# A change to a kernel

A Trainium2 kernel in raw Bass. Each change is traced through the code before it is run; then its result is given, and at the end why.

## The inputs

The reference program's inputs, by name, type and shape:

~~~text
x: float32 [6250, 512]
src: int32 [100000]
dst: int32 [100000]
node_vec1: float32 [6250, 1]
L0_gnn_W1: float32 [512, 8]
L0_gnn_b1: float32 [8]
L0_gnn_gamma: float32 [8]
L0_gnn_beta: float32 [8]
L0_gnn_W2: float32 [8, 512]
L0_gnn_b2: float32 [512]
L0_ffn_w_gate: float32 [1408, 512]
L0_ffn_w_up: float32 [1408, 512]
L0_ffn_w_down: float32 [512, 1408]
L1_gnn_alpha: float32 []
L1_gnn_W: float32 [512, 512]
L1_gnn_b: float32 [512]
L1_ffn_switch_w: float32 [16, 512]
L1_ffn_switch_b: float32 [16]
L1_ffn_expert_w: float32 [16, 512, 512]
L1_ffn_expert_b: float32 [16, 512]
~~~

## The kernel

This version passes the check below. Parts that the changes do not touch are left out, as marked.

~~~python
import concourse.bass as bass
from concourse import mybir
from contextlib import ExitStack
F32 = mybir.dt.float32
F32R = mybir.dt.float32r
BF16 = mybir.dt.bfloat16
F16 = mybir.dt.float16
I32 = mybir.dt.int32
I16 = mybir.dt.int16
U32 = mybir.dt.uint32
ALU = mybir.AluOpType
ACT = mybir.ActivationFunctionType
# ... lines 13 to 16 left out
D = 512
DK = D // P
NT = -(-N // P)
# ... lines 20 to 22 left out
EB = 7
EP = 112
C = EB * EP
U = 20
COLS = 4
V = 8
VS = 4
CU = -(-C // U)
CV = C // V
CX = C + U - 1
BY_U = -(-(1 << 16) // U)
assert all(n * BY_U >> 16 == n // U for n in range(C + 2 * U))
Q = 7
CQ = C // Q
BY_Q = -(-(1 << 16) // Q)
assert CQ * Q == C and all(n * BY_Q >> 16 == n // Q for n in range(C))
# ... lines 39 to 49 left out
HT = -(-NT // 2)
assert 4 * M * P <= E and 4 * M % V == 0 and M % MB == 0 and 4 * MB == U
# ... lines 52 to 54 left out
CN = CQ + NT + 1
DX = max(CX, CN * Q)
RING = 4
# ... lines 58 to 62 left out
H = 8
H3 = 3 * H
HX = 32
F = 1408
FB = F // P
NX = 16
CAP = int(1.2 * N / NX)
ET = -(-CAP // P)
XW = D + 4
FIRST = 64
# ... lines 73 to 97 left out
def gather_units(nc, pool, table, srcT, msg, landed, msg_ready, first=0):
    def arrived(u):
        pool.wait_ge(landed[u % 2], ((u - first) // 2 + 1) * V * 16)
        pool.sem_inc(msg_ready, V // VS)
    for u in range(first, CV):
        for c in range(u * V, (u + 1) * V):
            nc.gpsimd.indirect_dma_start(msg[:, c, :], None, table,
# ... lines 105 to 108 left out
UNITS = 1024
def tally(eng, name):
    register = eng.alloc_register(name)
    eng.reg_mov(register, 0)
    return register
def built(nc, eng, register):
    return nc.s_assert_within(eng.snap(register), 0, NT * (CU + 1), skip_runtime_bounds_check_because="counts the units of the tiles")
def tile_range(eng, ranges, t):
    both = eng.value_load(ranges[0:1, ds(t, 1)], min_val=UNITS, max_val=(CU + 1) * UNITS + C - 1)
    return both % UNITS, both // UNITS
def chunk_at(nc, first, b, k, size):
    at = nc.s_assert_within(first + b * U + k, 0, CX - size, skip_runtime_bounds_check_because=
                            "first + units * U <= CX, as block A computes the ranges")
    return ds(at, size)
def build_unit(nc, dve, c0, units, units_done, dstT, first, numbers, rel, onehot, msg, rest, mstage, split, related, ready, used, msg_ready):
    with dve.Fori(0, units) as b:
        n = built(nc, dve, units_done)
        dve.wait_ge(msg_ready, (c0 + (U + VS - 1)) // VS + b * (U // VS))
        dve.wait_ge(used, n + 1)
        at = chunk_at(nc, c0, b, 0, U)
        hi, mid, lo = (mstage[:, :, j * H:(j + 1) * H] for j in range(3))
        nc.vector.tensor_copy(hi, msg[:, at, :]).then_inc(split, 1)
        dve.wait_ge(split, n * 3 + 1)
        nc.vector.tensor_tensor(rest[:], msg[:, at, :], hi, ALU.subtract).then_inc(split, 1)
        dve.wait_ge(split, n * 3 + 2)
        nc.vector.tensor_copy(mid, rest[:]).then_inc(split, 1)
        dve.wait_ge(split, n * 3 + 3)
        nc.vector.tensor_tensor(lo, rest[:], mid, ALU.subtract)
        nc.vector.tensor_scalar(rel, dstT[:, at], first, None, ALU.subtract).then_inc(related, 1)
        dve.wait_ge(related, n + 1)
        full = (P, U // 2, P, 2)
        nc.vector.tensor_tensor(onehot, bc(numbers.unsqueeze(1), full), bc(rel.rearrange("p (g j) -> p g j", j=2).unsqueeze(2), full),
# ... lines 141 to 175 stand in the diff
    return nc.tensor.matmul(acc, identb[:], zerob[:, 0:H3], start=False, stop=True)
def sum_columns(nc, pe, t, units_done, ranges, own, mstage, identb, zerob, acc, onehot, ready, used):
    _, units = tile_range(pe, ranges, t)
    for j in range(COLS):
        nc.tensor.matmul(acc[j * HX:(j + 1) * HX, :], own if j == 0 else zerob[:], identb[:], start=True, stop=False)
    with pe.Fori(0, units):
        n = built(nc, pe, units_done)
        pe.reg_mov(units_done, n + 1)
        pe.wait_ge(ready, n + 1)
        for k in range(U):
            j = k % COLS
            last = nc.tensor.matmul(acc[j * HX:j * HX + H3, :], mstage[:, k, :], onehot[:, k // 2, :, k % 2], start=False, stop=False)
        last.then_inc(used, 1)
    for j in range(COLS):
        last = nc.tensor.matmul(acc[j * HX:(j + 1) * HX, :], zerob[:], identb[:], start=False, stop=True)
    return last
GROUPS = ((0, 1, 2, 3), (4, 5, 6))
def groups(loop, part):
# ... lines 194 to 200 left out
    first = {(FB - 1, 0.5): [(part.prepare, 0)], (FB - 1, 2): [(part.build, 0)]}
    ahead = {(0, 1): [(part.sums, 0)], (1, 2): [(part.build, 1)], (4, 2): [(part.sums, 3)]} | {
        (j, 2): [(part.sums, j - 1), (part.build, j)] for j in (2, 3)} | {
# ... lines 204 to 219 left out
    def group(i, g, after, before, second):
        def beside(*place):
            if before is not None:
                run(behind.get(place, ()), *before)
            if after is not None:
                run(ahead.get(place, ()), *after)
# ... lines 226 to 238 left out
    opening = [(part.prepare, 0), (part.prepare, 1), (part.prepare, 2), (part.prepare, 3),
               (part.build, 0), (part.sums, 0), (part.build, 1), (part.layer1, 0), (part.sums, 1), (part.build, 2), (part.layer1, 1),
               (part.sums, 2), (part.build, 3), (part.layer1, 2), (part.sums, 3), (part.layer1, 3),
# ... lines 242 to 259 left out
class Part:
    def __init__(self, gate=nothing, up=nothing, low=nothing, down=nothing, prepare=nothing, build=nothing, sums=nothing, layer1=nothing,
# ... lines 262 to 266 left out
        self.build, self.sums, self.layer1 = build, sums, layer1
# ... lines 268 to 270 left out
def program(nc, x, src, dst, node_vec, W1, b1, gamma, beta, W2, b2, w_gate, w_up, w_down,
            alpha, Wg, bg, switch_w, switch_b, expert_w, expert_b, out):
    with ExitStack() as whole:
# ... lines 274 to 288 left out
        extremes = dram("extremes", (2, C), F32)
        lo_rows = dram("lo_rows", (C, P), BF16)
        hi_rows = dram("hi_rows", (C, P), BF16)
# ... lines 292 to 299 left out
        identb = sb(whole, "identb", [P, P], BF16)
        iota = sb(whole, "iota", [P, P], F32)
        srcT = sb(whole, "srcT", [P, C], I32)
        dstT = sb(whole, "dstT", [P, DX], I16)
# ... lines 304 to 307 left out
        units = sb(whole, "units", [1, CN], I32)
        counts = sb(whole, "counts", [1, NT], I32)
        zerob = sb(whole, "zerob", [P, HX], BF16)
# ... lines 311 to 313 left out
        firsts = sb(convs, "firsts", [P, NT], F32)
        degroot = sb(convs, "degroot", [P, NT], F32)
        s = {n: sem("a_" + n) for n in (
            "ext_out const cleared src_in dst_in w1_in stats xn xT_ps xT h_ps h_used "
            "dve lists_f lists_ps lists_used lo_hi ol oh hist_used hist "
            "span var std degs degs_std span_ps spanr row_ps ranges lows highs numbers pool hid1 stored ".split())}
        x_in = [[sem(f"a_x_in{j}_{k}") for k in range(G)] for j in range(2)]
        with ExitStack() as ctx:
# ... lines 322 to 330 left out
            lohi_i = sb(ctx, "lohi_i", [P, 3, C], I32)
            lo_b = sb(ctx, "lo_b", [P, C], BF16)
            hi_b = sb(ctx, "hi_b", [P, C], BF16)
# ... lines 334 to 356 left out
            HG = C // (G * HU)
# ... lines 358 to 405 left out
            def _(pool):
# ... lines 407 to 410 left out
                nc.gpsimd.tensor_copy(identb[:], ident[:])
                nc.gpsimd.memset(zerob[:], 0.0)
# ... lines 413 to 419 left out
                nc.gpsimd.iota(firsts[:], [[P, NT]], base=0, channel_multiplier=0, allow_small_or_imprecise_dtypes=True)
                nc.gpsimd.memset(own3[:], 0.0)
                nc.gpsimd.memset(dstT[:, C:DX], FAR).then_inc(s["const"], 1)
                nc.gpsimd.iota(number[:], [[1, P], [0, 2]], base=0, channel_multiplier=0,
                               allow_small_or_imprecise_dtypes=True).then_inc(s["numbers"], 1)
            @block.vector
            def _(dve):
# ... lines 427 to 445 left out
                def turned_list(j):
                    lst, b0, b1 = LISTS[j]
                    into = (dstT, srcT)[lst][:, 0:C].rearrange("q (p b) -> q b p", b=EB)
# ... lines 449 to 465 left out
                def spans():
                    full = (EP, EB, NT)
                    tiles = bc(iota[0:EP, 0:NT].unsqueeze(1), full)
                    own.step(nc.vector.tensor_tensor(pres[:, 0], bc(mm[:, 0, :].unsqueeze(2), full), tiles, ALU.is_le))
                    own.step(nc.vector.tensor_tensor(pres[:, 1], bc(mm[:, 1, :].unsqueeze(2), full), tiles, ALU.is_ge))
# ... lines 471 to 478 left out
                def tile_ranges():
# ... lines 480 to 483 left out
                    own.step(nc.vector.tensor_scalar_min(r[2], r[2], float(C - 1)))
                    own.step(nc.vector.tensor_sub(r[3], r[0], r[2]))
                    own.step(nc.vector.tensor_scalar(r[3], r[3], 1.0, float(U - 1), ALU.max, ALU.add))
# ... lines 487 to 490 left out
                    own.step(nc.vector.scalar_tensor_tensor(r[4], r[5], float(UNITS), r[2], ALU.mult, ALU.add))
                    own.step(nc.vector.memset(ranges[0:1, NT:NT + 1], UNITS))
# ... lines 493 to 516 left out
                own.step(nc.vector.tensor_copy(lohi_i[:, 0, :], dstT[:, 0:C]))
# ... lines 518 to 521 left out
                dve.wait_ge(s["numbers"], 1)
# ... lines 523 to 556 left out
            def _(act):
# ... lines 558 to 565 left out
                for i in range(G):
# ... lines 567 to 569 left out
                    for k in range(G):
# ... lines 571 to 574 left out
                        nc.scalar.copy(xT[:, T % 2, :], pT[T % 2][:]).then_inc(s["xT"], 1)
# ... lines 576 to 582 left out
                    nc.scalar.copy(h1[:, i * G:(i + 1) * G, :].rearrange("p a b -> p (a b)"), hidden_at(i)).then_inc(s["h_used"], 1)
# ... lines 584 to 586 left out
            def _(pe):
# ... lines 588 to 599 left out
                nc.tensor.matmul(pD[:, 0:NT], identb[:], zeros[:], start=True, stop=False)
# ... lines 601 to 641 left out
                            turn(i, m)
                        if m > 0:
                            layer1(i, m - 1)
                nc.tensor.matmul(pD[:, 0:NT], identb[:], zeros[:], start=False, stop=True).then_inc(s["hist"], 1)
        ffn = whole.enter_context(ExitStack())
        wgu_hi = sb(ffn, "wgu_hi", [P, 2 * FB, DK, P], F32R)
        wgu_lo = sb(ffn, "wgu_lo", [P, 2 * FB, DK // 2, P], F32R)
        wscale = sb(ffn, "wscale", [P, 2 * FB, DK // 2], F32)
        onehot = sb(ffn, "onehot", [P, U, P], BF16)
        mstage = sb(ffn, "mstage", [P, U, H3], BF16)
# ... lines 652 to 658 stand in the diff
        hi_in = [sem(f"b_hi_in{j}") for j in range(LB)]
        landed = [sem(f"b_landed{h}") for h in range(2)]
        with ExitStack() as ctx:
            msg = sb(ctx, "msg_b", [P, CX, H3], BF16)
            sc = sb(ctx, "sc", [P, 3, FB], F32)
            vec = sb(ctx, "vec", [P, 3, H], F32)
            agg = sb(ctx, "agg", [P, NT, H], F32)
            mean = sb(ctx, "mean", [P, NT], F32)
            var = sb(ctx, "bvar", [P, NT], F32)
            rstd = sb(ctx, "rstd", [P, NT], F32)
# ... lines 669 to 671 left out
            picked = sb(ctx, "picked", [P, 2, U, H], F32)
            prest = sb(ctx, "prest", [P, U, H], F32)
# ... lines 674 to 676 left out
            far = sb(ctx, "far", [P, 4 * P], BF16)
# ... lines 678 to 682 left out
            parts = sb(ctx, "parts", [P, 3, 2, H, HT], BF16)
            numbers = sb(ctx, "numbers_b", [P, P, 2], BF16)[:]
            rels = sb(ctx, "rels", [P, 2, U], BF16)
# ... lines 686 to 693 left out
            onehots = [onehot, sb(ctx, "onehot_b", [P, U, P], BF16)]
            mstages = [mstage, sb(ctx, "mstage_b", [P, U, H3], BF16)]
            ext = sb(ctx, "ext", [1, 2, C], F32)
# ... lines 697 to 701 left out
            pairs = [o[:].rearrange("p u n -> p (u n)").rearrange("p (g n j) -> p g n j", n=P, j=2) for o in onehots]
# ... lines 703 to 713 left out
            def _(sp):
                def low(g):
                    if g >= LB:
                        sp.wait_ge(s["evens"], g - LB + 1)
                        sp.wait_ge(s["odds"], g - LB + 1)
                        sp.wait_ge(s["besides"], g - LB + 1)
# ... lines 720 to 726 left out
                def down(i):
                    if i > 0:
                        sp.wait_ge(s["d_wq"], i)
                    sp.dma_start(wdraw[:].rearrange("p a b -> p (a b)"), w_down[i * P:(i + 1) * P, :]).then_inc(wd_in, 16)
                def keep(i):
                    sp.wait_ge(s["d_lo"], (i + 1) * 3)
                    for j in range(2):
                        sp.dma_start(wd_rows[:, :, j, i * P:(i + 1) * P].rearrange("b f o -> f b o"),
                                     wdT[:, j, :, :].bitcast(F32)).then_inc(s["d_out"], 16)
# ... lines 736 to 753 left out
                sp.wait_ge(s["d_out"], DK * 32)
# ... lines 755 to 761 left out
            def _(pool):
# ... lines 763 to 766 left out
                nc.gpsimd.memset(outside[:], 0.0).then_inc(s["blanked"], 1)
                pool.wait_ge(s["blanked"], 1)
                nc.gpsimd.affine_select(out=outside[:], in_=outside[:], compare_op=ALU.not_equal, fill=OUTSIDE, base=0,
                                        pattern=[[0, H], [1, HT]], channel_multiplier=-1).then_inc(s["numbers"], 1)
                nc.gpsimd.iota(numbers, [[1, P], [0, 2]], base=0, channel_multiplier=0, allow_small_or_imprecise_dtypes=True).then_inc(s["numbers"], 1)
                nc.gpsimd.iota(number[:], [[1, CN]], base=0, channel_multiplier=0, allow_small_or_imprecise_dtypes=True).then_inc(s["numbered"], 1)
                nc.gpsimd.memset(msg[:, C:CX, :], 0.0).then_inc(s["tail"], 1)
                pool.wait_ge(s["tail"], 1)
                gather_units(nc, pool, hid1_rows, srcT, msg, landed, s["msg"], 4 * M // V)
                pool.sem_inc(s["msg"], U // VS)
            @block.vector
            def _(dve):
# ... lines 779 to 787 left out
                def wide(q):
                    j, at = q % 2, q // 2 + q % 2 * FB
# ... lines 790 to 792 left out
                    own.step(nc.vector.tensor_copy(wscale[:, at, :], even))
# ... lines 794 to 799 left out
                def wide_rest(q):
                    j, at = q % 2, q // 2 + q % 2 * FB
                    dve.wait_ge(s["hi"], q + 1)
                    nc.vector.tensor_tensor(wgu_lo[:, at], pW[:, j].rearrange("p (e b) c -> p e b c", b=2)[:, :, 1, :],
                                            wgu_hi[:, at].rearrange("p (e b) c -> p e b c", b=2)[:, :, 1, :].bitcast(F32),
                                            ALU.subtract).then_inc(s["lo_done"], 1)
                def down(i):
                    dve.wait_ge(wd_in, (i + 1) * 16)
                    quantize(wdraw[:], [wdq[:], under_q[:]], FB)
                    nc.vector.tensor_tensor(wdq[:], wdq[:], bc(sc[:, 0, 0:FB].unsqueeze(2), (P, FB, P)), ALU.mult).then_inc(s["d_wq"], 1)
                    dve.wait_ge(s["d_wq"], i + 1)
                def down_rest(i, m):
                    g = slice(4 * m, min(4 * m + 4, FB))
                    dve.wait_ge(s["d_hi"], i * 3 + m + 1)
                    nc.vector.tensor_tensor(wdT[:, 1, g, :], pW[:, m % 2, 0:g.stop - g.start, :],
                                            wdT[:, 0, g, :].bitcast(F32), ALU.subtract).then_inc(s["d_lo"], 1)
                def odd(g):
                    dve.wait_ge(lo_in[g % LB], (g // LB + 1) * 16)
                    if g >= AHEAD:
                        dve.wait_ge(s["prod"], g - AHEAD + 1)
                    nc.vector.tensor_scalar(los[:, g % AHEAD, 1, :], lo8[:, g % LB, :], lanes[:, 3:4], None, ALU.is_equal).then_inc(s["odds"], 1)
                def pick(g):
                    dve.wait_ge(s["prod"], g + 1)
                    if g >= 2 * MB and g % MB == 0:
                        dve.wait_ge(s["picked"], (g // MB - 1) * 4 - 2)
                    nc.vector.tensor_reduce(picked[:, g // MB % 2, 4 * (g % MB):4 * (g % MB) + 4, :].rearrange("p (b c) f -> p b (c f)", b=2),
                                            pG[g % AHEAD][:, :, 0:2 * H * HT].rearrange("p b (c h) -> p b c h", h=HT),
                                            AX, ALU.max).then_inc(s["reduced"], 1)
                def split_picked(q, m):
                    value = picked[:, q % 2]
                    part = [msg[:, q * U:(q + 1) * U, j * H:(j + 1) * H] for j in range(3)]
                    if m == 0:
                        dve.wait_ge(s["reduced"], (q + 1) * MB)
                    if q > 0 or m > 0:
                        dve.wait_ge(s["picked"], q * 4 + m)
# ... lines 835 to 842 left out
                    last.then_inc(s["picked"], 1)
                for j in range(3):
                    for k in range(2):
                        last = nc.vector.tensor_copy(parts[:, j, k], own3[:, :, j * H:(j + 1) * H].rearrange("p (h k) f -> p k f h", k=2)[:, k])
                own.step(last)
                dve.sem_inc(s["parts"], 1)
# ... lines 849 to 861 left out
                        if kind == "down" and back == 3:
                            down_rest(i, 0)
                            down_rest(i, 1)
                        if kind == "down" and back == 5:
                            down_rest(i, 2)
                        if kind == "wide" and back == 0:
                            wide(i)
                        if kind == "down" and back == 0:
                            down(i)
                for m in range(4):
                    split_picked(M // MB - 1, m)
                dve.wait_ge(s["picked"], M // MB * 4)
                dve.sem_inc(s["msg"], 4 * M // VS)
                dve.wait_ge(s["ext_in"], 32)
                u = [ur[0:1, j, :] for j in range(3)]
                own.step(nc.vector.memset(ur[:], 1.0))
                lists = ext[0:1].rearrange("a m (u q) -> a m u q", q=Q)
                own.step(nc.vector.tensor_reduce(u[0][:, 0:CQ], lists[:, 0], AX, ALU.min))
                own.step(nc.vector.tensor_reduce(u[1][:, 0:CQ], lists[:, 1], AX, ALU.max))
                own.step(nc.vector.tensor_scalar_min(ur[0:1, 0:2, 0:CQ], ur[0:1, 0:2, 0:CQ], float(NT - 1)))
                own.step(nc.vector.tensor_sub(u[1][:, 0:CQ], u[1][:, 0:CQ], u[0][:, 0:CQ]))
                own.step(nc.vector.scalar_tensor_tensor(u[2][:, 0:CQ], u[0][:, 0:CQ], float(FIRST), u[1][:, 0:CQ], ALU.mult, ALU.add))
                own.step(nc.vector.tensor_scalar_add(u[2][:, 0:CQ], u[2][:, 0:CQ], 1.0))
                dve.wait_ge(s["numbered"], 1)
                own.step(nc.vector.tensor_scalar_mul(u[0], number[:], float(BY_R)))
                own.step(nc.vector.tensor_copy(units[:], u[0]))
                own.step(nc.vector.tensor_single_scalar(units[:], units[:], 16, ALU.arith_shift_right))
                own.step(nc.vector.tensor_copy(u[0], units[:]))
                own.step(nc.vector.scalar_tensor_tensor(u[1], u[0], -float(RING), number[:], ALU.mult, ALU.add))
                own.step(nc.vector.scalar_tensor_tensor(u[2], u[1], float(FIRST * FIRST), u[2], ALU.mult, ALU.add))
                own.step(nc.vector.tensor_copy(units[:], u[2]))
# ... lines 893 to 902 left out
                own.step(nc.vector.tensor_add(v[4], v[a], tile))
                own.step(nc.vector.tensor_scalar_add(v[5], v[4], 1.0))
                own.step(nc.vector.tensor_sub(v[5][:, 1:NT], v[4][:, 1:NT], v[4][:, 0:NT - 1]))
                own.step(nc.vector.tensor_copy(counts[:], v[5]))
                dve.wait_ge(s["numbers"], 2)
                units_done, free, ended, ahead = (tally(dve, n) for n in ("units_done", "free", "ended", "ahead"))
                dve.reg_mov(free, 1)
                load_range(dve, ahead, ranges, 0)
                def reduce(t, j):
                    dve.wait_ge(s["agg"], t + 1)
# ... lines 913 to 919 stand in the diff
                    for j in range(2):
                        tile(h * 2 + (j + 1), 1 - j)
                        reduce(h * 2 + j, j)
                reduce(NT - 1, 0)
                dve.wait_ge(s["agg_used"], NT + 2)
                dve.wait_ge(s["small_in"], 48)
                full = (P, NT, H)
                b1_, gamma_, beta_ = (bc(vec[:, j, :].unsqueeze(1), full) for j in range(3))
                def tt(o, a, b, op):
                    own.step(nc.vector.tensor_tensor(o, a, b, op))
                per_node = lambda v: bc(v[:].unsqueeze(2), full)
                tt(agg[:], agg[:], hid[:], ALU.add)
                tt(agg[:], agg[:], per_node(dinv), ALU.mult)
                tt(agg[:], agg[:], b1_, ALU.add)
                own.step(nc.vector.tensor_reduce(mean[:], agg[:], AX, ALU.add))
                own.step(nc.vector.tensor_scalar_mul(mean[:], mean[:], 1.0 / H))
                tt(agg[:], agg[:], per_node(mean), ALU.subtract)
                tt(sq, agg[:], agg[:], ALU.mult)
# ... lines 938 to 942 left out
                tt(agg[:], agg[:], per_node(rstd), ALU.mult)
                tt(agg[:], agg[:], gamma_, ALU.mult)
                tt(agg[:], agg[:], beta_, ALU.add)
                own.step(nc.vector.tensor_scalar_max(agg[:], agg[:], 0.0))
                tt(hid[:], agg[:], per_node(dinv), ALU.mult)
# ... lines 948 to 954 left out
            def _(act):
                def wide(q):
                    act.wait_ge(s["ps"], q + 1)
                    nc.scalar.copy(wgu_hi[:, q // 2 + q % 2 * FB].rearrange("p a c -> p (a c)"),
                                   pW[:, q % 2].rearrange("p a c -> p (a c)")).then_inc(s["hi"], 1)
                def down(i, m):
                    if i > 0 and m == 0:
                        act.wait_ge(s["d_out"], i * 32)
                    g = slice(4 * m, min(4 * m + 4, FB))
                    act.wait_ge(s["d_ps"], i * 3 + m + 1)
                    nc.scalar.copy(wdT[:, 0, g, :], pW[:, m % 2, 0:g.stop - g.start, :]).then_inc(s["d_hi"], 1)
                def low(g):
                    act.wait_ge(lo_in[g % LB], (g // LB + 1) * 16)
                    if g > 0:
                        act.wait_ge(s["evens"], g)
                    nc.scalar.activation(far[:], lo8[:, g % LB, :], ACT.Abs, bias=lanes[:, 0:1]).then_inc(s["far"], 1)
                    if g >= AHEAD:
                        act.wait_ge(s["prod"], g - AHEAD + 1)
                    act.wait_ge(hi_in[g % LB], (g // LB + 1) * 16)
                    nc.scalar.activation(beside[0:HT, g % AHEAD, :], hi8[:, g % LB, :], ACT.Abs, bias=lanes[0:HT, 0:1]).then_inc(s["besides"], 1)
                    act.wait_ge(s["far"], g + 1)
                    nc.scalar.activation(los[:, g % AHEAD, 0, :], far[:], ACT.Relu, bias=lanes[:, 2:3], scale=-1.0).then_inc(s["evens"], 1)
                act.wait_ge(s["lanes"], 4)
                for g in range(AHEAD):
                    low(g)
                for g in range(M):
                    for back in (4, 1):
                        kind, i = piece_at(g, back)
                        if kind == "down" and back == 4:
                            down(i, 2)
                        if kind == "down" and back == 1:
                            down(i, 0)
                            down(i, 1)
                        if kind == "wide" and back == 1:
# ... lines 989 to 994 stand in the diff
            def _(pe):
                def products(g):
                    pe.wait_ge(s["besides"], g + 1)
                    pe.wait_ge(s["evens"], g + 1)
                    pe.wait_ge(s["odds"], g + 1)
                    if g >= AHEAD:
                        pe.wait_ge(s["reduced"], g - AHEAD + 1)
                    for k in range(4):
                        into = pG[g % AHEAD][:, k // 2, k % 2 * H * HT:(k % 2 + 1) * H * HT]
                        nc.tensor.matmul(into, beside[:, g % AHEAD, k * P:(k + 1) * P], outside[:].rearrange("p f h -> p (f h)"), start=True, stop=False)
                        for b in range(2):
                            for j in range(3):
                                last = nc.tensor.matmul(into, los[:, g % AHEAD, b, k * P:(k + 1) * P], parts[:, j, b].rearrange("p f h -> p (f h)"),
                                                        start=False, stop=(b == 1 and j == 2))
                    last.then_inc(s["prod"], 1)
# ... lines 1010 to 1016 left out
                def down(i, m):
                    if m == 0:
                        pe.wait_ge(s["d_wq"], i + 1)
                        pe.wait_ge(s["lo_done"], 2 * FB)
                    if i > 0 or m == 2:
                        pe.wait_ge(s["d_lo"], i * 3 + (1 if m == 2 else 0))
                    for k in range(4 * m, min(4 * m + 4, FB)):
                        last = nc.tensor.transpose(pW[:, m % 2, k - 4 * m, :], wdq[:, k, :], ident[:])
                    last.then_inc(s["d_ps"], 1)
                pe.wait_ge(s["numbers"], 1)
                pe.wait_ge(s["parts"], 1)
# ... lines 1028 to 1035 left out
                            down(i, 0)
                            down(i, 1)
                        if kind == "wide" and back == 1:
                            wide(i)
                    if g + AHEAD < M:
                        products(g + AHEAD)
                pe.wait_ge(s["d_lo"], DK * 3)
                pe.sem_inc(s["used"], 1)
                pe.sem_inc(s["agg_used"], 2)
                units_done = tally(pe, "units_done")
# ... lines 1046 to 1052 stand in the diff
                tile(NT - 1, 0)
        next_stage()
        s = {n: sem("c_" + n) for n in (
            "tail lanes evens odds besides blanked outsides prod reduced parts far small_in nv_clear msg fence fence_sp fence_pe fence_dve onehot used split agg own_rows aggT conv relu "
            "related x1 var std rs xn xT_ps xT_hi xT_lo gate_ps up_ps gate_a gate_b up_a up_b silu hmul h_hi h_lo down x2 var2 std2 rs2 "
            "xn2 row_hi row_lo dve".split())}
        landed = [sem(f"c_landed{h}") for h in range(2)]
        lo_in = [sem(f"c_lo_in{j}") for j in range(LC)]
        hi_in = [sem(f"c_hi_in{j}") for j in range(LC)]
        x_in = [sem(f"c_x_in{k}") for k in range(G)]
# ... lines 1063 to 1065 left out
        with ExitStack() as ctx:
            msg = sb(ctx, "msg_c", [P, CX, H], F32)
            mrest = sb(ctx, "mrest", [P, U, H], F32)
# ... lines 1069 to 1073 left out
            far = sb(ctx, "far_c", [P, 4 * P], BF16)
# ... lines 1075 to 1079 left out
            parts = sb(ctx, "parts_c", [P, 3, 2, H, HT], BF16)
# ... lines 1081 to 1090 left out
            def part(name, *shape):
# ... lines 1092 to 1094 left out
                at = small[:, taken[0]:taken[0] + n]
                taken[0] += n
                names = "abc"[:len(shape)]
                return at.rearrange(f"p ({' '.join(names)}) -> p {' '.join(names)}", **dict(zip(names, shape))) if len(shape) > 1 else at
# ... lines 1099 to 1110 left out
            fetched = [accs[0], accs[1], gates]
            assert len(fetched) == AHEAD
# ... lines 1113 to 1123 left out
            numbers = sb(ctx, "numbers_c", [P, P, 2], BF16)[:]
            rel = sb(ctx, "rel_c", [P, U], BF16)[:]
            pairs = onehot[:].rearrange("p u n -> p (u n)").rearrange("p (g n j) -> p g n j", n=P, j=2)
# ... lines 1127 to 1136 left out
            def _(pool):
                nc.gpsimd.memset(msg[:, C:CX, :], 0.0).then_inc(s["tail"], 1)
                pool.wait_ge(s["tail"], 1)
# ... lines 1140 to 1143 left out
                nc.gpsimd.memset(outside[:], 0.0).then_inc(s["blanked"], 1)
                pool.wait_ge(s["blanked"], 1)
                nc.gpsimd.affine_select(out=outside[:], in_=outside[:], compare_op=ALU.not_equal, fill=OUTSIDE, base=0,
                                        pattern=[[0, H], [1, HT]], channel_multiplier=-1).then_inc(s["outsides"], 1)
                gather_units(nc, pool, hid2_rows, srcT, msg, landed, s["msg"], 4 * MC // V)
                pool.sem_inc(s["msg"], U // VS)
            @block.sync
            def _(sp):
# ... lines 1152 to 1155 left out
                def low(g):
                    if g >= LC:
                        sp.wait_ge(s["evens"], g - LC + 1)
                        sp.wait_ge(s["odds"], g - LC + 1)
                        sp.wait_ge(s["besides"], g - LC + 1)
# ... lines 1161 to 1166 left out
                for j in range(COLS):
                    for m in range(3):
                        at = j * HX + m * H
                        sp.dma_start(w2b[at:at + H, :], W2).then_inc(s["small_in"], 16)
# ... lines 1171 to 1192 left out
                groups(sp.Fori, Part(gate=gate, rows=rows))
# ... lines 1194 to 1198 left out
            def _(pe):
                for n in ("used", "silu", "hmul", "xT_lo", "gate_b", "up_a", "up_b"):
                    pe.sem_inc(s[n], 1)
                pe.sem_inc(s["down"], 2)
                def products(g):
                    pe.wait_ge(s["besides"], g + 1)
                    pe.wait_ge(s["evens"], g + 1)
                    pe.wait_ge(s["odds"], g + 1)
                    if g >= AHEAD:
                        pe.wait_ge(s["reduced"], g - AHEAD + 1)
                    for k in range(4):
                        into = fetched[g % AHEAD][:, k // 2, k % 2 * H * HT:(k % 2 + 1) * H * HT]
                        nc.tensor.matmul(into, beside[:, g % AHEAD, k * P:(k + 1) * P], outside[:].rearrange("p f h -> p (f h)"), start=True, stop=False)
                        for b in range(2):
                            for j in range(3):
                                last = nc.tensor.matmul(into, los[:, g % AHEAD, b, k * P:(k + 1) * P], parts[:, j, b].rearrange("p f h -> p (f h)"),
                                                        start=False, stop=(b == 1 and j == 2))
                    last.then_inc(s["prod"], 1)
                pe.wait_ge(s["outsides"], 1)
                pe.wait_ge(s["parts"], 1)
# ... lines 1219 to 1221 left out
                units_done = tally(pe, "units_done2")
                def sums(i, k, j):
# ... lines 1224 to 1232 left out
                    sum_columns(nc, pe, T, units_done, ranges, own_rows[:, j, :], mstage, identb, zerob, sums_at(i, k), pairs,
                                s["onehot"], s["used"]).then_inc(s["agg"], 1)
# ... lines 1235 to 1289 left out
                groups(pe.Fori, Part(sums=sums, layer1=layer1, turn=turn, gate=gate, up=up, down=down))
            @block.scalar
            def _(act):
                def low(g):
                    act.wait_ge(lo_in[g % LC], (g // LC + 1) * 16)
                    if g > 0:
                        act.wait_ge(s["evens"], g)
                    nc.scalar.activation(far[:], lo8[:, g % LC, :], ACT.Abs, bias=lanes[:, 0:1]).then_inc(s["far"], 1)
                    if g >= AHEAD:
                        act.wait_ge(s["prod"], g - AHEAD + 1)
                    act.wait_ge(hi_in[g % LC], (g // LC + 1) * 16)
                    nc.scalar.activation(beside[0:HT, g % AHEAD, :], hi8[:, g % LC, :], ACT.Abs, bias=lanes[0:HT, 0:1]).then_inc(s["besides"], 1)
                    act.wait_ge(s["far"], g + 1)
                    nc.scalar.activation(los[:, g % AHEAD, 0, :], far[:], ACT.Relu, bias=lanes[:, 2:3], scale=-1.0).then_inc(s["evens"], 1)
# ... lines 1304 to 1309 left out
                def sums(i, k, j):
                    T = i * G + k
                    act.wait_ge(s["agg"], T + 1)
                    before_tile(act, "conv", i, k - j, 1)
                    nc.scalar.copy(aggT[:, j, :], sums_at(i, k)).then_inc(s["aggT"], 1)
# ... lines 1315 to 1333 left out
                def turn(i, k, j):
                    T, g = i * G + k, int(k >= 4)
                    act.wait_ge(s["xT_ps"], T + 1)
                    nc.scalar.copy(xT[g][:, 0, :, j * P:(j + 1) * P], turn_at(i, k)).then_inc(s["xT_hi"], 1)
# ... lines 1338 to 1342 left out
                def up(i, g, f):
# ... lines 1344 to 1352 left out
                    nc.scalar.copy(hT[:, slot, 0, 0:n], sil[:, 0:n]).then_inc(s["h_hi"], 1)
# ... lines 1354 to 1357 left out
                def rows(i, k, j):
# ... lines 1359 to 1366 left out
                    nc.scalar.copy(pair[:, k % 2, 0, :], xn[:, j % 2, :]).then_inc(s["row_hi"], 1)
                groups(act.Fori, Part(sums=sums, layer1=layer1, scale=scale, norm=norm, turn=turn, gate=gate, up=up,
                                      scale_rows=scale_rows, rows=rows))
            @block.vector
            def _(dve):
                own = Steps(dve, s["dve"])
                for j in range(3):
                    for k in range(2):
                        last = nc.vector.tensor_copy(parts[:, j, k], own3[:, :, j * H:(j + 1) * H].rearrange("p (h k) f -> p k f h", k=2)[:, k])
                own.step(last)
                dve.sem_inc(s["parts"], 1)
                def odd(g):
                    dve.wait_ge(lo_in[g % LC], (g // LC + 1) * 16)
                    if g >= AHEAD:
                        dve.wait_ge(s["prod"], g - AHEAD + 1)
                    nc.vector.tensor_scalar(los[:, g % AHEAD, 1, :], lo8[:, g % LC, :], lanes[:, 3:4], None, ALU.is_equal).then_inc(s["odds"], 1)
                def pick(g):
                    dve.wait_ge(s["prod"], g + 1)
                    nc.vector.tensor_reduce(msg[:, 4 * g:4 * g + 4, :].rearrange("p (b c) f -> p b (c f)", b=2),
                                            fetched[g % AHEAD][:, :, 0:2 * H * HT].rearrange("p b (c h) -> p b c h", h=HT),
                                            AX, ALU.max).then_inc(s["reduced"], 1)
# ... lines 1388 to 1392 left out
                own.step(nc.vector.tensor_copy(numbers, bc(iota[:].unsqueeze(2), (P, P, 2))))
# ... lines 1394 to 1398 left out
                dve.wait_ge(s["reduced"], MC)
                dve.sem_inc(s["msg"], 4 * MC // VS)
                units_done = tally(dve, "units_done2")
# ... lines 1402 to 1404 left out
                def build(i, k, j):
                    T = i * G + k
                    before_tile(dve, "agg", i, k, 3)
                    nc.vector.tensor_copy(own_rows[:, j, :], own3[:, ds(T, 1), :].rearrange("p a b -> p (a b)")).then_inc(s["own_rows"], 1)
                    build_unit(nc, dve, *at_tile.pop(0), units_done, dstT, first_id[:], numbers, rel, pairs, msg, mrest, mstage, s["split"], s["related"], s["onehot"], s["used"], s["msg"])
                    own.step(nc.vector.tensor_scalar_add(first_id[:], first_id[:], float(P)))
# ... lines 1411 to 1418 left out
                def stats_of(g, m, ready):
# ... lines 1420 to 1428 left out
                    dve.sem_inc(ready, 1)
# ... lines 1430 to 1483 left out
                groups(dve.Fori, Part(prepare=prepare, low=low, build=build, layer1=layer1, stats=stats, scale=scale, turn=turn, gate=gate, up=up,
# ... lines 1485 to 1490 left out
        s = {n: sem("d_" + n) for n in (
            "w_in small_in bias_in fence fence_sp fence_pe fence_dve fence_act rows_ready rows_used oh_ready mm_done added whole "
            "loaded loads const bg3 wT_ps wT scaled aT_ps aT conv res x3 var std rs xf xT_ps xT logits lg_done lg expd onehot cum placed "
            "mapped map_ps map_free z tok_out tok_free indexed blank cleared dve pool".split())}
# ... lines 1495 to 1497 left out
        es = {n: sem("e_" + n) for n in "wT_ps wT wT_lo xe xT_ps xT xT_lo y_ps biased y".split()}
# ... lines 1499 to 1504 left out
        with ExitStack() as ctx:
            sums_memory = ExitStack()
            agg = sb(sums_memory, "agg3", [P, NT, D], F32)
# ... lines 1508 to 1515 left out
            be = sb(ctx, "be", [P, 2, D], F32)
# ... lines 1517 to 1574 left out
            def counter(eng, name, start=0):
                register = eng.alloc_register(name)
                eng.reg_mov(register, start)
                return register
            def count(eng, register, top_):
                return nc.s_assert_within(eng.snap(register), 0, top_, skip_runtime_bounds_check_because=
                                          "counts units or visits, of which there are CN and CN * NT at most")
            def tile_units(eng, T):
                return eng.value_load(counts[0:1, ds(T, 1)], min_val=1, max_val=CN)
            def unit(eng, u):
                return eng.value_load(units[0:1, ds(u, 1)], min_val=1, max_val=FIRST * FIRST * RING)
            def agg_at(t):
                return agg[:, ds(t, 1), :].rearrange("p a b -> p (a b)")
            def third(loop, tile, early, late, enter, leave):
                def steps(i, ahead, place):
                    for k, step in ahead.get(place, ()):
# ... lines 1591 to 1656 left out
            def _(pool):
# ... lines 1658 to 1680 left out
                def gather(e, m):
                    n, at = sizes[m], e * ET + m
                    nc.gpsimd.indirect_dma_start(er[0:n, e % 2, m, :], None, x3_rows,
                                                 bass.IndirectOffsetOnAxis(ap=index[0:n, 0, at:at + 1], axis=0)).then_inc(er_in[e % 2][m], 16)
# ... lines 1685 to 1703 left out
            def _(sp):
# ... lines 1705 to 1709 left out
                def load(i, k):
# ... lines 1711 to 1713 left out
                    wait_alone(sp, s["loads"], T * 16 + 16, s["loaded"])
# ... lines 1715 to 1724 left out
                def finish(i, k):
# ... lines 1726 to 1730 left out
                    sp.dma_start(out[ds(T * P, rows_), :], agg[0:rows_, ds(T, 1), :].rearrange("p a b -> p (a b)")).then_inc(o_out[k], 16)
                sp.wait_ge(s["bg3"], 1)
                third(sp.Fori, ((1, load), (0, None), (-2, keep), (0, None)), *plan(token=place, finish=finish),
# ... lines 1734 to 1764 left out
            def _(pe):
# ... lines 1766 to 1782 left out
                nc.tensor.matmul(pV[:, 1, :], ident[:], agg[:, 0, :], start=True, stop=True).then_inc(s["mm_done"], 1)
                at_unit, at_visit = counter(pe, "unit"), counter(pe, "visit")
                ahead_tile, ahead_unit = counter(pe, "ahead_tile"), counter(pe, "ahead_unit")
                def load_ahead(register, value):
                    pe.reg_mov(register, value)
                def loaded(register, top_):
                    return nc.s_assert_within(pe.snap(register), 1, top_, skip_runtime_bounds_check_because="checked when it was loaded")
                load_ahead(ahead_tile, tile_units(pe, 0))
                load_ahead(ahead_unit, unit(pe, 0))
                def sums(i, k):
                    T = i * G + k
                    with pe.Fori(0, loaded(ahead_tile, CN)):
                        u = count(pe, at_unit, CN - 2)
                        pair = loaded(ahead_unit, FIRST * FIRST * RING)
                        tiles = pair % FIRST
                        wait_alone(pe, s["rows_ready"], u + 1, s["fence_pe"])
                        at = nc.s_assert_within(pair // (FIRST * FIRST), 0, RING - 1, skip_runtime_bounds_check_because="block B's table of units")
                        with pe.Fori(0, tiles):
# ... lines 1801 to 1803 left out
                            for c in range(Q):
                                for m in range(2):
                                    last = nc.tensor.matmul(
                                        pV[:, ds(to, 1), :].rearrange("p a d -> p (a d)"),
                                        oh[:, ds(to, 1), c, :].rearrange("p a d -> p (a d)"),
                                        rows[:, ds(at, 1), c, m * D:(m + 1) * D].rearrange("p a d -> p (a d)"),
# ... lines 1810 to 1813 left out
                            pe.reg_mov(at_visit, v + 1)
                        pe.reg_mov(at_unit, u + 1)
# ... lines 1816 to 1851 left out
                def cumulate(i, _):
                    wait_alone(pe, s["onehot"], i + 1, s["fence_pe"])
# ... lines 1854 to 1863 left out
                third(pe.Fori, ((1, sums), (0, turn_sums), (0, None), (-1, convolve), (0, None)),
# ... lines 1865 to 1923 left out
            def _(act):
                act.wait_ge(s["blank"], 1)
                for t in range(CLEARED, NT):
                    nc.scalar.copy(agg[:, t, :], bc(blank[:], (P, D))).then_inc(s["cleared"], 1)
                act.sem_inc(s["cleared"], 1)
                for c in range(DK):
                    act.wait_ge(s["wT_ps"], c + 1)
                    nc.scalar.copy(wgT[:, c, :], pW[:]).then_inc(s["wT"], 1)
                act.wait_ge(s["wT_ps"], DK + 1)
                nc.scalar.copy(swT[:].rearrange("p a b -> p (a b)"), pT[:, 0, 0:DK * NX]).then_inc(s["wT"], 1)
# ... lines 1934 to 1941 left out
                def sums_out(i, k):
# ... lines 1943 to 1945 left out
                    nc.scalar.copy(aT[:, k % 2], pT[:]).then_inc(s["aT"], 1)
                def residual(i, k):
                    T = i * G + k
                    act.wait_ge(s["loaded"], T + 1)
# ... lines 1950 to 1960 left out
                def turn(i, k):
# ... lines 1962 to 1966 left out
                    nc.scalar.copy(into, turned[:]).then_inc(s["xT"], 1)
# ... lines 1968 to 1977 left out
                third(act.Fori, ((0, scale), (0, sums_out), (0, residual), (0, None), (0, None)),
                      *plan(stats=stats, norm=norm, turn=turn, routes=routes, finish=finish), lambda i: None, lambda: None)
                def copy_weights(e, c):
# ... lines 1981 to 1983 left out
                    nc.scalar.copy(weT[:, e % 2, 0, c, :], pWT[c % 2][:].rearrange("p a b -> p (a b)")).then_inc(es["wT"], 1)
# ... lines 1985 to 1990 left out
                def copy_rows(f, e, m, n):
# ... lines 1992 to 1994 left out
                    nc.scalar.copy(erT[:, f % 2, 0, :, 0:n], pXT[f % 2][:, :, 0:n]).then_inc(es["xT"], 1)
# ... lines 1996 to 2040 left out
            def _(dve):
# ... lines 2042 to 2052 left out
                own.step(nc.vector.memset(agg[:, 0:CLEARED, :], 0.0))
# ... lines 2054 to 2070 left out
                def add_pending(v):
                    wait_alone(dve, s["mm_done"], v + 4, s["fence_dve"])
                    at = agg_at(count(dve, pending, NT - 1))
                    nc.vector.tensor_tensor(at, at, pV[:, ds((v + 1) % 2, 1), :].rearrange("p a b -> p (a b)"),
                                            ALU.add).then_inc(s["added"], 1)
                def sums(i, k):
                    with dve.Fori(0, tile_units(dve, i * G + k)):
                        u = count(dve, at_unit, CN - 1)
                        pair = unit(dve, u)
                        first, tiles = pair // FIRST % FIRST, pair % FIRST
                        with dve.Fori(0, tiles) as j:
                            v = count(dve, at_visit, CN * NT)
                            tile = nc.s_assert_within(first + j, 0, NT - 1, skip_runtime_bounds_check_because="block B's table of units")
                            wait_alone(dve, s["added"], v + 1, s["fence_dve"])
                            nc.vector.scalar_tensor_tensor(
                                oh[:, ds(v % 2, 1)].rearrange("p a q n -> p (a q) n"), bc(ids.unsqueeze(1), (P, Q, P)), bases[:, ds(tile, 1)],
                                bc(dstT[:, ds(u * Q, Q)].unsqueeze(2), (P, Q, P)), ALU.add, ALU.is_equal).then_inc(s["oh_ready"], 1)
                            add_pending(v)
                            dve.reg_mov(pending, tile)
                            dve.reg_mov(at_visit, v + 1)
                        dve.reg_mov(at_unit, u + 1)
# ... lines 2092 to 2122 left out
                def routes(i, _):
# ... lines 2124 to 2134 left out
                    dve.sem_inc(s["onehot"], 1)
# ... lines 2136 to 2178 left out
                third(dve.Fori, ((1, sums), (0, complete), (0, None), (-2, residual), (0, None)),
# ... lines 2180 to 2248 left out
def split3(nc, own, out3, val, rest):
    parts = [out3[:, 0:NT, j * H:(j + 1) * H] for j in range(3)]
    r = [rest[:, j, :].rearrange("p (t f) -> p t f", f=H) for j in range(2)]
    own.step(nc.vector.tensor_copy(parts[0], val[:]))
    own.step(nc.vector.tensor_tensor(r[0], val[:], parts[0], ALU.subtract))
    own.step(nc.vector.tensor_copy(parts[1], r[0]))
    own.step(nc.vector.tensor_tensor(r[1], r[0], parts[1], ALU.subtract))
    own.step(nc.vector.tensor_copy(parts[2], r[1]))
# ... lines 2257 to 2275 left out
~~~

## The check

Each version is built for the chip and then run in the instruction-level simulator with its race detector on. The run must end, and the outputs must be finite and agree with the reference within bounds. A version can fail by a data race, a semaphore race, a deadlock, NaN or inf, wrong values, a read of memory that it has not written, or a refusal by the build. The simulator fills memory that was never written with NaN and refuses most reads of bytes that still belong to an earlier tile. The race detector takes semaphore waits and drains, with what follows from them, as order. Queue order serves between TensorE's matmuls and transposes, except in the row-tile case below; on another engine it does not order a compute instruction's write after an earlier compute instruction's read, whatever the distance. It also counts as data races, when nothing orders them, two engines on one PSUM bank and 32-partition quadrant, reads included; two matmuls from different row tiles of one tiling mode into one bank and quadrant; and two Pool instructions in which different Q7 cores both read or both write the same 16 partitions, the cores being counted from each operand's start partition. A wait on an engine's compute instruction covers its earlier compute instructions. Most reads of SBUF or PSUM bytes last written under another tensor's name are refused, padding included.

## Change 1, to the kernel above

~~~diff
--- before.py
+++ after.py
@@ -141,35 +141,47 @@
                                 ALU.is_equal).then_inc(ready, 1)
         dve.reg_mov(units_done, n + 1)
         dve.wait_ge(ready, n + 1)
-def build(nc, dve, b, n, c0, t, firsts, dstT, numbers, rel, pairs, msg, mstage, related, ready, msg_ready):
+def build(nc, dve, b, n, c0, t, firsts, dstT, numbers, rel, pairs, related, ready, msg_ready):
     dve.wait_ge(msg_ready, (c0 + (U + VS - 1)) // VS + b * (U // VS))
     at = chunk_at(nc, c0, b, 0, U)
     nc.vector.tensor_scalar(rel, dstT[:, at], firsts[:, ds(t, 1)], None, ALU.subtract).then_inc(related, 1)
-    nc.vector.tensor_copy(mstage[:], msg[:, at, :])
     dve.wait_ge(related, n + 1)
     full = (P, U // 2, P, 2)
     nc.vector.tensor_tensor(pairs, bc(numbers.unsqueeze(1), full), bc(rel.rearrange("p (g j) -> p g j", j=2).unsqueeze(2), full),
                             ALU.is_equal).then_inc(ready, 1)
 def load_range(eng, ahead, ranges, t):
     eng.reg_mov(ahead, eng.value_load(ranges[0:1, ds(t, 1)], min_val=UNITS, max_val=(CU + 1) * UNITS + C - 1))
-def build_units_beside(nc, dve, t, ahead, units_done, free, ended, ranges, firsts, dstT, numbers, rel, pairs, msg, mstage, related, ready, used, msg_ready):
+def build_units_beside(nc, dve, t, ahead, units_done, free, ended, ranges, firsts, dstT, numbers, rel, pairs, related, ready, used, msg_ready):
     both = nc.s_assert_within(dve.snap(ahead), UNITS, (CU + 1) * UNITS + C - 1, skip_runtime_bounds_check_because="checked when it was loaded")
     with dve.Fori(0, both // UNITS) as b:
         n = built(nc, dve, units_done)
         dve.wait_ge(used, nc.s_assert_within(dve.snap(free), 1, NT * (CU + 1) + 1, skip_runtime_bounds_check_because="units of the tiles, plus one"))
-        build(nc, dve, b, n, both % UNITS, t, firsts, dstT, numbers, rel, pairs, msg, mstage, related, ready, msg_ready)
+        build(nc, dve, b, n, both % UNITS, t, firsts, dstT, numbers, rel, pairs, related, ready, msg_ready)
         dve.reg_mov(units_done, n + 1)
         dve.reg_mov(free, n + 2)
     dve.reg_mov(free, built(nc, dve, ended) + 1)
     dve.reg_mov(ended, built(nc, dve, units_done))
     load_range(dve, ahead, ranges, t + 1)
-def sum_rows(nc, pe, t, units_done, ranges, mstage, identb, zerob, acc, pairs, ready, used):
+def stage_units_beside(nc, act, t, ahead, units_done, free, ended, ranges, msg, mstage, staged, used, msg_ready):
+    both = nc.s_assert_within(act.snap(ahead), UNITS, (CU + 1) * UNITS + C - 1, skip_runtime_bounds_check_because="checked when it was loaded")
+    with act.Fori(0, both // UNITS) as b:
+        n = built(nc, act, units_done)
+        act.wait_ge(used, nc.s_assert_within(act.snap(free), 1, NT * (CU + 1) + 1, skip_runtime_bounds_check_because="units of the tiles, plus one"))
+        act.wait_ge(msg_ready, (both % UNITS + (U + VS - 1)) // VS + b * (U // VS))
+        nc.scalar.copy(mstage[:], msg[:, chunk_at(nc, both % UNITS, b, 0, U), :]).then_inc(staged, 1)
+        act.reg_mov(units_done, n + 1)
+        act.reg_mov(free, n + 2)
+    act.reg_mov(free, built(nc, act, ended) + 1)
+    act.reg_mov(ended, built(nc, act, units_done))
+    load_range(act, ahead, ranges, t + 1)
+def sum_rows(nc, pe, t, units_done, ranges, mstage, identb, zerob, acc, pairs, ready, staged, used):
     _, units = tile_range(pe, ranges, t)
     nc.tensor.matmul(acc, identb[:], zerob[:, 0:H3], start=True, stop=False)
     with pe.Fori(0, units):
         n = built(nc, pe, units_done)
         pe.reg_mov(units_done, n + 1)
         pe.wait_ge(ready, n + 1)
+        pe.wait_ge(staged, n + 1)
         for k in range(U):
             last = nc.tensor.matmul(acc, pairs[:, k // 2, :, k % 2], mstage[:, k, :], start=False, stop=False)
         last.then_inc(used, 1)
@@ -652,7 +664,7 @@
         next_stage()
         s = {n: sem("b_" + n) for n in (
             "numbered lanes ext_in fence small_in wq ps hi lo_done dve msg onehot used agg agg_used var std hid2 stored "
-            "tail picked d_wq d_ps d_hi d_lo d_out evens odds blanked besides prod reduced parts far numbers related".split())}
+            "tail picked d_wq d_ps d_hi d_lo d_out evens odds blanked besides prod reduced parts far numbers related staged".split())}
         w_in = [sem(f"b_w_in{j}") for j in range(2)]
         wd_in = sem("b_wd_in")
         lo_in = [sem(f"b_lo_in{j}") for j in range(LB)]
@@ -913,7 +925,7 @@
                     nc.vector.tensor_reduce(agg[:, ds(t, 1), :].rearrange("p a b -> p (a b)"),
                                             pW[:, j, 0, 0:H3].rearrange("p (a f) -> p f a", f=H), AX, ALU.add).then_inc(s["agg_used"], 1)
                 def tile(t, j):
-                    build_units_beside(nc, dve, t, ahead, units_done, free, ended, ranges, firsts, dstT, numbers, rels[:, j, :], pairs[j], msg, mstages[j],
+                    build_units_beside(nc, dve, t, ahead, units_done, free, ended, ranges, firsts, dstT, numbers, rels[:, j, :], pairs[j],
                                        s["related"], s["onehot"], s["used"], s["msg"])
                 tile(0, 0)
                 with dve.Fori(0, NT // 2) as h:
@@ -989,6 +1001,15 @@
                             wide(i)
                     if g + AHEAD < M:
                         low(g + AHEAD)
+                units_done, free, ended, ahead = (tally(act, n) for n in ("units_done", "free", "ended", "ahead"))
+                act.reg_mov(free, 1)
+                load_range(act, ahead, ranges, 0)
+                def tile(t, j):
+                    stage_units_beside(nc, act, t, ahead, units_done, free, ended, ranges, msg, mstages[j], s["staged"], s["used"], s["msg"])
+                tile(0, 0)
+                with act.Fori(0, NT // 2) as h:
+                    for j in range(2):
+                        tile(h * 2 + (j + 1), 1 - j)
                 act.wait_ge(s["var"], 1)
                 nc.scalar.activation(rstd[:], var[:], ACT.Sqrt).then_inc(s["std"], 1)
             @block.tensor
@@ -1046,7 +1067,7 @@
                 def tile(t, j):
                     pe.wait_ge(s["agg_used"], t + 1)
                     sum_rows(nc, pe, t, units_done, ranges, mstages[j], identb, zerob, pW[:, j, 0, 0:H3], pairs[j],
-                             s["onehot"], s["used"]).then_inc(s["agg"], 1)
+                             s["onehot"], s["staged"], s["used"]).then_inc(s["agg"], 1)
                 with pe.Fori(0, NT // 2) as h:
                     for j in range(2):
                         tile(h * 2 + j, j)
~~~

### Trace

1. Hunks in order.
- `build` and `build_units_beside` lose `msg, mstage` and the `tensor_copy(mstage[:], msg[:, at, :])`. DVE keeps its waits on `msg` and `used`, and still writes `rel` and `pairs`.
- `stage_units_beside` is new. On ACT it waits for `used` and `msg`, copies 20 chunks of `msg` to `mstage` and increments `staged`. It has four registers.
- `sum_rows` gains `pe.wait_ge(staged, n + 1)`.
- The block B semaphore list gains `staged`.
- The DVE `tile` drops two arguments.
- The ACT program gains the tally, `load_range` and the tile loop, before the wait for `var`.
- The PE `tile` passes `s["staged"]`.

2. Operands. `scalar.copy` reads `msg_b`, BF16 `[P, 20, 24]` in SBUF, and writes `mstage`, BF16 `[P, 20, 24]` in SBUF. ScalarE may read and write SBUF, and BF16 through FP32 and back is exact. The new memory is nil. The column start is a register value through `chunk_at`, the same bounded form that DVE used. Nothing illegal shows.

3. Trip counts. ACT runs `tile(0,0)`, then for h = 0 tiles 1 and 2 with slots 1 and 0, on to the last pair. With NT odd, as `reduce(NT - 1, 0)` and the loops imply, that makes NT tiles, the same as DVE and PE. The last `load_range` reads `ranges[NT]`, which `memset(ranges[0:1, NT:NT + 1], UNITS)` filled in block A. PE already reads `ranges` in block B. The stage boundary `next_stage()` has a left-out body, so its ordering of ACT is not judged here.

4. Can ACT overwrite `mstage` under PE? Take one unit per tile.
- Tile 0: n = 0, slot 0, free = 1, `used >= 1`, met by PE's `sem_inc(s["used"], 1)`. Afterwards free = ended + 1 = 1 and ended = 1.
- Tile 1: n = 1, slot 1, `used >= 1`. Afterwards free = 2 and ended = 2.
- Tile 2: n = 2, slot 0, `used >= 2`, which comes from the last matmul of unit 0.
- Within a tile of two units, the second waits for free = n + 2, so the first unit has been consumed.

The slot reuse is closed by that `used` wait, and matmuls complete in program order.

5. Does PE read before the copy ends? `staged` rises by one per unit, from ACT's copy itself, so it is a completion increment. PE waits for n + 1. Only ACT increments it. `onehot` still guards `pairs`. The removed copy took no wait with it, because `related` and `ready` come from other DVE instructions.

6. Who increments `msg`, and can ACT's wait tell them apart? There are three sources:
- Pool: `pool.sem_inc(msg_ready, V // VS)`, +2 per landed gather unit, starting at unit `4 * M // V`.
- Pool: one final +5, `pool.sem_inc(s["msg"], U // VS)`.
- DVE: `dve.sem_inc(s["msg"], 4 * M // VS)`, that is +M, for chunks 0 to 4M − 1, after `dve.wait_ge(s["picked"], M // MB * 4)`.

The count means "chunks from 0 upward are ready" only once DVE's M is in. In the old code the waiter was DVE, whose own +M stood before every wait, so only Pool's ordered increments were left open. The waiter is now ACT.

7. First trip on ACT. With c0 = 0 the threshold is (0 + 23) // 4 + 0 = 5. Pool's first three gather units give 2, 4, 6, and 6 passes the wait with no contribution from DVE. DVE's +M alone (M is a multiple of MB = 5, and even since 4M % 8 = 0, so at least 10) passes it too. Question: does something earlier on ACT order it after DVE's increment?

8. The `used >= 1` wait comes from PE after `pe.wait_ge(s["d_lo"], DK * 3)`. The `d_lo` increments are issued by DVE in `down_rest`, inside its main loop. The final four `split_picked(M // MB - 1, m)` and the `sem_inc` on `msg` stand after that loop. So `used >= 1` does not imply the +M. ACT's own `low` waits reach `prod`, `evens`, `far` and loaded inputs only; none follows the increment. The printed ACT tail goes straight from `low(g + AHEAD)` into the tally. Nothing printed on Pool makes the gathers wait for DVE's `picked` either: `gather_units` follows the `tail` wait.

9. Does the data itself race as well? For unit 0, chunks 0 to 19 were written by `split_picked` with q = 0. Its position in the loop is left out, but it probably precedes the last `d_lo`, in which case `used >= 1` covers it. Tile 1's first unit may run under the same `used >= 1` and reads a few chunks further, most likely early q as well. Later units need `used >= 2`, which needs PE's unit 0, hence DVE's `onehot`, which follows the +M in DVE order. So bytes are probably right while the semaphore count is ambiguous on the first one or two waits.

10. Do later waits repair that? From `used >= 2` on, DVE's increment is ordered before ACT's wait and only Pool's sequence remains. That is safe, but the first wait has already been met by either source.

11. Remaining places. `rstd` and `var` follow the loop, and DVE reaches `var` only after `agg_used` NT + 2, which needs all ACT copies; ACT does not wait on `var` before them, so no cycle. ACT waits on `used` and `msg`, PE on `onehot`, `staged` and `agg_used`; DVE builds tile t + 1 before reducing t. Tile 1's first ACT copy needs only `used >= 1`, which PE's `sem_inc` meets, and the `msg` count, and later copies the consumption of earlier units, so no deadlock.

12. Weighing. Slot reuse, shapes and progress close. What stays open is ACT's first `wait_ge(msg_ready, 5)`, where unordered Pool and DVE increments can each satisfy it, on every schedule's ordering graph. A data race on `msg` is possible but would need a late `split_picked`. The forecast is a semaphore race on `msg`.

Verdict before the run: it fails with a semaphore race (chance of passing: 10 in 100).

### Result

The version failed with a semaphore race.

~~~text
SemaphoreRace: DVE (I-5561) increments semaphore 110:b_msg from 91 to 201 and is not ordered after Activation (I-42204)'s wait for it >= 5, which can be met by Pool (I-3203) (incremented it to 2), Pool (I-3229) (incremented it to 4), Pool (I-3255) (incremented it to 6) and also by this update: on hardware the wait may pass after either.
~~~

## Trying a fix

Steps 6 to 8 found it. Pool's 43 gather units and final 5 make the message's 91; DVE's M = 110 makes 201. ACT must be ordered after that increment. DVE's first `onehot` increment follows it, so waiting there needs no new semaphore. Block C's printed `msg` waits stay on DVE.

~~~diff
--- before.py
+++ after.py
@@ -1005,4 +1005,5 @@
                 act.reg_mov(free, 1)
                 load_range(act, ahead, ranges, 0)
+                act.wait_ge(s["onehot"], 1)
                 def tile(t, j):
                     stage_units_beside(nc, act, t, ahead, units_done, free, ended, ranges, msg, mstages[j], s["staged"], s["used"], s["msg"])
~~~

The wait places DVE's increment of 110, and its earlier writes to `msg`, before every ACT wait on `msg`; Pool's remaining increments are in its own order, as they were for DVE. DVE's unit 0 needs `used` and `msg` but not `staged`, so no cycle arises. The remaining risk is a second fault in ACT's new loop, such as its reads of `ranges` or something in left-out lines, that the first race hid. Chance of passing: 85 in 100.

The patched version passed the check.

The run confirms that, with ACT held behind DVE's first `onehot` increment, no race, deadlock or wrong value remains under the check; the patched version was not run on a chip. The patch cures the fault but adds more order than needed: ACT's first copy now also waits for DVE's unit table and unit 0's `pairs`, an overlap the change allowed. ACT keeps the copies. Nothing printed needs the same repair elsewhere.

## Why change 1 failed

The message shows the rule: where the waiter is not already ordered after increments that meet its wait for at least a count, an increment that the wait did not count races when it could help meet the wait in place of one that was counted and is ordered neither after the wait nor after the increments that the wait counted. Here Pool's first three units met the wait, and DVE's increment was ordered after neither. Before the change `build` waited on `msg` on DVE, behind DVE's own `dve.sem_inc(s["msg"], 4 * M // VS)`, so only Pool's increments stayed open there.

On a chip the wait could pass early, but the first unit's bytes are ready. ACT's last `low` follows `prod` >= 107 (AHEAD 3), hence `reduced` >= 104, and `pick(100)` waited for `picked` >= 74: chunks 0 to 359 are written. Pool's 91 alone admits starts up to 344. Only a tile 1 starting at 341 to 344 would reach past chunk 359, so harm is unlikely; a faulty run is not shown.

The trace in hindsight. The forecast before the first run was right. Steps 7 and 8 decided it and hold, though the message does not name `used`. Step 9 guessed from left-out lines that the q = 0 write "probably precedes the last `d_lo`"; the printed `prod`, `reduced` and `picked` waits order it before ACT's first unit without that guess. The patched version differs from the failing one only in ACT's wait for `onehot`, so slot reuse, `staged` and progress, closed in steps 4, 5 and 11, hold under the check, progress with that wait added.

To carry over. When a wait on a semaphore with several incrementing engines moves to another engine, look at each increment which used to precede it in the old engine's program. If it could help meet the new wait in place of an increment that the wait counts, and nothing that the new waiter is already ordered after meets that wait, it needs a path to the new waiter, unless it is ordered after the wait or after the increments that the wait counts; a path to the data alone does not satisfy the check.
